# A change to a kernel

A Trainium2 kernel in Tile for eight cores. Each change is traced through the code before it is run; then its result is given, and at the end why.

## The inputs

From the reference program:

~~~python
kernel_name = 'mk_vit_tower_d1_tok_img512_r4_0a3ec5'
~~~

The reference program's inputs, by name, type and shape, before any split over the cores:

~~~text
x: bfloat16 [64, 3, 224, 224]
L0_tok_w: bfloat16 [128, 768]
L0_tok_b: bfloat16 [128]
L0_attn_Wq: bfloat16 [512, 128]
L0_attn_Wkv: bfloat16 [1024, 128]
L0_attn_Wo: bfloat16 [128, 512]
L0_ffn_router_w: bfloat16 [11, 128]
L0_ffn_W1: bfloat16 [6, 128, 341]
L0_ffn_b1: bfloat16 [6, 341]
L0_ffn_W2: bfloat16 [6, 341, 128]
L0_ffn_b2: bfloat16 [6, 128]
~~~

## The kernel

This version passes the check below.

~~~python
from contextlib import ExitStack
import concourse.bass as bass
import concourse.tile as tile
from concourse import mybir
BF = mybir.dt.bfloat16
F32 = mybir.dt.float32
I32 = mybir.dt.int32
ET = mybir.EngineType
U32 = mybir.dt.uint32
AF = mybir.ActivationFunctionType
OP = mybir.AluOpType
AX = mybir.AxisListType
PARTS = [(6,), (5, 1), (4, 2), (4, 1, 1), (3, 3), (3, 2, 1), (3, 1, 1, 1), (2, 2, 2),
         (2, 2, 1, 1), (2, 1, 1, 1, 1), (1, 1, 1, 1, 1, 1)]
ORDER = [0, 1, 2, 3, 4, 5, 7, 8, 6, 9, 10, 11, 12]
PIECES = {
    0: [(0, 0, 4, lambda h: 4 * h, lambda h: 0), (1, 0, 4, lambda h: 4 * h + 2, lambda h: 0)],
    1: [(0, 4, 2, lambda h: 4 * h, lambda h: 4), (1, 4, 2, lambda h: 4 * h + 2, lambda h: 4),
        (0, 6, 2, lambda h: 4 * h + 1, lambda h: 0), (1, 6, 1, lambda h: 3, lambda h: 3),
        (1, 7, 1, lambda h: 3, lambda h: 4 * h)],
    2: [(0, 8, 1, lambda h: 4 * h, lambda h: 6), (1, 8, 1, lambda h: 4 * h + 2, lambda h: 6),
        (0, 9, 4, lambda h: 4 * h + 1, lambda h: 2), (1, 11, 1, lambda h: 4 * h + 1, lambda h: 6),
        (1, 9, 2, lambda h: 3, lambda h: 4 * h + 1)],
    3: [],
}
GROUP = [list(range(8))]
def input_shard_spec():
    return {"x": (None, None, "core_a", "core_b")}
def kernel(tc, ins, outs):
    nc = tc.nc
    ins = {k: v[:] for k, v in ins.items()}
    x = ins["x"]
    out = outs[0][:]
    es = ExitStack()
    def bc(ap, dim, n):
        shp = list(ap.shape)
        shp[dim] = n
        return ap.broadcast_to(shp)
    def after(inst, gate):
        tc.add_manual_dep(inst.ins, gate.ins.name,
                          mybir.DependencyInfo(mybir.DependencyClass.NoSync, mybir.DependencyReason.DATA),
                          reason="one table load")
    with es:
        con = es.enter_context(tc.sbuf_pool(name="con", bufs=1))
        wk = es.enter_context(tc.sbuf_pool(name="wk", bufs=2))
        big = es.enter_context(tc.psum_pool(name="big", bufs=3))
        sm = es.enter_context(tc.psum_pool(name="sm", bufs=2))
        pid = nc.sync.partition_id()
        hb = pid % 2
        xs = con.tile([128, 2, 64, 112], BF, name="xs")
        nc.scalar.preload_act_table_set("natural_log_exp_and_others")
        wt = con.tile([128, 1024], BF, name="wt")
        nc.scalar.dma_start(out=wt[:, 0:768], in_=ins["L0_tok_w"])
        def load_row(c, hf, s, r):
            p0 = hf * 64 + c * 16
            nc.sync.dma_start(out=xs[p0:p0 + 16, s],
                              in_=x[:, c, bass.ds(hb * 64 + r * 16, 16), :].rearrange("b h w -> h b w"))
        for c in range(3):
            load_row(c, 0, 0, 0)
            load_row(c, 0, 1, 2)
        bt = con.tile([128, 128], BF, name="bt")
        nc.scalar.dma_start(out=bt[:], in_=bc(ins["L0_tok_b"].unsqueeze(0), 0, 128))
        wq = con.tile([128, 4, 128], BF, name="wq")
        nc.sync.dma_start(out=wq[:], in_=ins["L0_attn_Wq"].rearrange("(c p) d -> p c d", p=128))
        wkv = con.tile([128, 8, 128], BF, name="wkv")
        nc.sync.dma_start(out=wkv[:], in_=ins["L0_attn_Wkv"].rearrange("(c p) d -> p c d", p=128))
        for c in range(3):
            load_row(c, 1, 0, 1)
        for c in range(3):
            p0 = 64 + c * 16
            nc.sync.dma_start(out=xs[p0:p0 + 16, 1, :, 0:16],
                              in_=x[:, c, 48:64, 48:64].rearrange("b h w -> h b w"))
            nc.sync.dma_start(out=xs[p0:p0 + 16, 1, :, 16:64],
                              in_=x[:, c, 48:64, bass.ds(hb * 64, 48)].rearrange("b h w -> h b w"))
        wo = con.tile([128, 512], BF, name="wo")
        nc.sync.dma_start(out=wo[:], in_=ins["L0_attn_Wo"])
        rw = con.tile([16, 128], BF, name="rw")
        nc.sync.dma_start(out=rw[0:11], in_=ins["L0_ffn_router_w"])
        w1s, w2s, b1s = [], [], []
        SLOT = {0: [(0, 0)], 1: [(0, 1)], 2: [(0, 2), (1, 3)], 3: [(1, 4)], 4: [(1, 5)],
                5: [(1, 6), (2, 7)], 6: [(2, 8)], 7: [(2, 9)]}
        for g in range(2):
            b1r = con.tile([8, 128], BF, name=f"b1r_{g}")
            fb = ins["L0_ffn_b1"][3 * g:3 * g + 3].rearrange("e f -> (e f)")
            nc.vector.memset(b1r[:], 0.0)
            nc.sync.dma_start(out=b1r[0:7], in_=fb[0:896].rearrange("(t p) -> t p", p=128))
            nc.sync.dma_start(out=b1r[7:8, 0:127], in_=fb[896:1023].unsqueeze(0))
            b1s.append(b1r)
        b2b = con.tile([128, 6, 128], BF, name="b2b")
        for g in range(2):
            w1 = con.tile([128, 1024], BF, name=f"w1_{g}")
            nc.vector.memset(w1[:, 1023:1024], 0.0)
            nc.sync.dma_start(out=w1[:, 0:1023].rearrange("p (e f) -> p e f", e=3),
                              in_=ins["L0_ffn_W1"][3 * g:3 * g + 3].rearrange("e d f -> d e f"))
            w2 = con.tile([128, 10, 128], BF, name=f"w2_{g}")
            nc.vector.memset(w2[:, 2:4], 0.0)
            nc.vector.memset(w2[:, 6:8], 0.0)
            nc.vector.memset(w2[:, 9], 0.0)
            f2 = ins["L0_ffn_W2"][3 * g:3 * g + 3].rearrange("e f d -> (e f) d")
            nc.sync.dma_start(out=w2[:, 0:2], in_=f2[0:256].rearrange("(t p) d -> p t d", p=128))
            nc.sync.dma_start(out=w2[0:85, 2], in_=f2[256:341])
            nc.sync.dma_start(out=w2[85:128, 3], in_=f2[341:384])
            nc.sync.dma_start(out=w2[:, 4:6], in_=f2[384:640].rearrange("(t p) d -> p t d", p=128))
            nc.sync.dma_start(out=w2[0:42, 6], in_=f2[640:682])
            nc.sync.dma_start(out=w2[42:128, 7], in_=f2[682:768])
            nc.sync.dma_start(out=w2[:, 8], in_=f2[768:896])
            nc.sync.dma_start(out=w2[0:127, 9], in_=f2[896:1023])
            if g == 0:
                nc.sync.dma_start(out=b2b[:], in_=bc(ins["L0_ffn_b2"].unsqueeze(0), 0, 128))
            w1s.append(w1)
            w2s.append(w2)
        ident = con.tile([128, 128], BF, name="ident")
        nc.gpsimd.memset(ident[:], 0.0)
        nc.gpsimd.affine_select(out=ident[:], in_=ident[:], pattern=[[-1, 128]], compare_op=OP.not_equal,
                                fill=1.0, base=0, channel_multiplier=1)
        nc.vector.memset(wt[:, 768:1024], 0.0)
        mask = con.tile([128, 2, 64], BF, name="mask")
        nc.gpsimd.memset(mask[:], 0.0)
        for tr in range(2):
            sg = 1 if tr else -1
            for X in range(2):
                v = mask[X * 64:X * 64 + 64, tr]
                nc.gpsimd.affine_select(out=v, in_=v, pattern=[[sg, 64]], compare_op=OP.is_ge,
                                        fill=-8.0e6, base=0, channel_multiplier=-sg)
        sel = con.tile([128, 8, 64], BF, name="sel")
        for X in range(2):
            nc.vector.tensor_copy(
                out=sel[X * 64:X * 64 + 64],
                in_=bc(ident[X * 64:X * 64 + 64, X * 64:X * 64 + 8].unsqueeze(2), 2, 64))
        pw = con.tile([128, 11, 6], F32, name="pw")
        nc.vector.memset(pw[:], 0.0)
        for i, p in enumerate(PARTS):
            j = 0
            while j < len(p):
                k = j
                while k < len(p) and p[k] == p[j]:
                    k += 1
                nc.vector.memset(pw[:, i, j:k], p[j] / 6.0)
                j = k
        iota = con.tile([128, 11], F32, name="iota")
        nc.gpsimd.iota(iota[:], pattern=[[1, 11]], base=0, channel_multiplier=0,
                       allow_small_or_imprecise_dtypes=True)
        onesb = con.tile([128, 1], BF, name="onesb")
        nc.vector.memset(onesb[:], 1.0)
        epsb = con.tile([128, 1], F32, name="epsb")
        nc.vector.memset(epsb[:], 1e-5)
        mpads = []
        for i in range(2):
            mp = con.tile([128, 128], BF, name=f"mpad{i}")
            nc.vector.memset(mp[:], 0.0)
            mpads.append(mp)
        vs = con.tile([128, 13, 8, 65], BF, name="vs")
        nc.vector.memset(vs[:, :, :, 64:65], 1.0)
        wtT = con.tile([128, 16, 128], BF, name="wtT")
        pt = big.tile([128, 2048], BF, name="pt", tag="big")
        for pwi in range(16):
            ap = wt[:].rearrange("p (c h w) -> p (c h) w", c=4, h=16)[:, :, pwi]
            for hf in range(2):
                nc.tensor.transpose(pt[hf * 64:hf * 64 + 64, pwi * 128:(pwi + 1) * 128], ap, ident[:])
        wtTf = wtT[:].rearrange("p a b -> p (a b)")
        nc.vector.tensor_copy(out=wtTf[:, 0:1024], in_=pt[:, 0:1024])
        nc.scalar.copy(out=wtTf[:, 1024:2048], in_=pt[:, 1024:2048])
        qkvT = con.tile([128, 12, 128], BF, name="qkvT")
        pt2 = big.tile([128, 2048], BF, name="pt2", tag="big")
        for c in range(12):
            s_ = wq[:, c] if c < 4 else wkv[:, c - 4]
            nc.tensor.transpose(pt2[:, c * 128:(c + 1) * 128], s_, ident[:])
        nc.vector.tensor_copy(out=qkvT[:].rearrange("p a b -> p (a b)"), in_=pt2[:, 0:1536])
        woT = con.tile([128, 4, 128], BF, name="woT")
        rwT = con.tile([128, 2, 16], BF, name="rwT")
        b1T = con.tile([128, 2, 8], F32, name="b1T")
        pt3 = big.tile([128, 2048], BF, name="pt3", tag="big")
        for c in range(4):
            nc.tensor.transpose(pt3[:, c * 128:(c + 1) * 128], wo[:, c * 128:(c + 1) * 128], ident[:])
        nc.tensor.transpose(pt3[:, 512:523], rw[0:11, :], ident[0:11, 0:11])
        for g in range(2):
            nc.tensor.transpose(pt3[:, 528 + 8 * g:536 + 8 * g], b1s[g][:], ident[0:8, 0:8])
        nc.vector.tensor_copy(out=woT[:].rearrange("p a b -> p (a b)"), in_=pt3[:, 0:512])
        nc.vector.tensor_copy(out=rwT[:, 0, 0:11], in_=pt3[:, 512:523])
        nc.vector.tensor_scalar(out=rwT[:, 1, 0:11], in0=pt3[:, 512:523], scalar1=0.5, scalar2=None, op0=OP.mult)
        nc.vector.tensor_copy(out=b1T[:].rearrange("p a b -> p (a b)"), in_=pt3[:, 528:544])
        hs = con.tile([128, 13, 128], F32, name="hs")
        yT = con.tile([128, 1664], BF, name="yT")
        qT = con.tile([128, 4, 1600], BF, name="qT")
        kT = con.tile([128, 4, 1600], BF, name="kT")
        h2 = con.tile([128, 13, 128], F32, name="h2")
        y2T = con.tile([128, 1664], BF, name="y2T")
        chunks = [(0, 4), (4, 8), (8, 12), (12, 13)]
        def npart(pos):
            return 64 if pos == 12 else 128
        gates = []
        def layernorm_T(src, dstT, p0, p1, nm):
            n = p1 - p0
            P = npart(p0)
            st = wk.tile([128, 4, 6], F32, name="st" + nm)
            mv = wk.tile([128, 4, 2], F32, name="mv" + nm)
            for i in range(n):
                nc.vector.bn_stats(out=st[0:P, i], in_=src[0:P, p0 + i])
                nc.vector.bn_aggr(out=mv[0:P, i], in_=st[0:P, i])
            rs = wk.tile([128, 4], F32, name="rs" + nm)
            nc.scalar.activation(rs[0:P, 0:n], mv[0:P, 0:n, 1], AF.Ln, bias=epsb[0:P])
            gates.append(nc.scalar.activation(rs[0:P, 0:n], rs[0:P, 0:n], AF.Exp, scale=-0.5))
            ps = sm.tile([128, 512], BF, name="lnps", tag="sm")
            for i in range(n):
                yb = wk.tile([128, 128], BF, name="yb" + nm, bufs=4)
                nc.gpsimd.tensor_scalar(out=yb[0:P], in0=src[0:P, p0 + i], scalar1=mv[0:P, i, 0:1],
                                        scalar2=rs[0:P, i:i + 1], op0=OP.subtract, op1=OP.mult)
                nc.tensor.transpose(ps[:, i * 128:i * 128 + P], yb[0:P], ident[0:P, 0:P])
            w = n * 128 if P == 128 else 64
            nc.scalar.copy(out=dstT[:, p0 * 128:p0 * 128 + w], in_=ps[:, 0:w])
        def tok_lhs(t, pwi):
            hf = 0 if t < 7 else 64
            xv = xs[hf:hf + 48]
            xm = xv.rearrange("p s b w -> p (s b) w")
            if t <= 10:
                return [(0, 128, xm[:, :, (t % 7) * 16 + pwi])]
            if t == 11:
                return [(0, 64, xm[:, 0:64, 64 + pwi]), (64, 64, xm[:, 0:64, 96 + pwi])]
            return [(0, 64, xm[:, 0:64, 80 + pwi])]
        def embed(p0, p1):
            AB = big.tile([128, 2, 4, 128], F32, name="emb", tag="big")
            place = {}
            cnt = [0, 0]
            for pos in range(p0, p1):
                hfi = 0 if ORDER[pos] < 7 else 1
                place[pos] = (hfi, cnt[hfi])
                cnt[hfi] += 1
            for j in range(4):
                todo = [pos for pos in range(p0, p1) if place[pos][1] == j]
                for pwi in range(16):
                    for pos in todo:
                        t = ORDER[pos]
                        hfi, k = place[pos]
                        for o0, m, lh in tok_lhs(t, pwi):
                            nc.tensor.matmul(AB[o0:o0 + m, hfi, k], lhsT=lh,
                                             rhs=wtT[hfi * 64:hfi * 64 + 48, pwi], start=(pwi == 0), stop=(pwi == 15))
            P = npart(p0)
            q0 = p0
            for hfi in range(2):
                n = cnt[hfi]
                if n:
                    nc.vector.tensor_tensor(out=hs[0:P, q0:q0 + n], in0=AB[0:P, hfi, 0:n],
                                            in1=bc(bt[0:P].unsqueeze(1), 1, n), op=OP.add)
                q0 += n
        def qkv(ci):
            p0, p1 = chunks[ci]
            c0 = p0 * 128
            w = 64 if p0 == 12 else (p1 - p0) * 128
            for i, (dst, b0) in enumerate(((qT, 0), (kT, 4))):
                for cc in range(2):
                    ps = big.tile([128, 2, 512], F32, name="qkps", tag="big")
                    for j in range(2):
                        nc.tensor.matmul(ps[:, j, 0:w], lhsT=qkvT[:, b0 + cc * 2 + j], rhs=yT[:, c0:c0 + w],
                                         start=True, stop=True)
                    nc.scalar.copy(out=dst[:, cc * 2:cc * 2 + 2, c0:c0 + w], in_=ps[:, :, 0:w])
            for pos in range(p0, p1):
                P = npart(pos)
                ps = sm.tile([128, 512], F32, name="vps", tag="sm")
                nc.tensor.matmul(ps[0:P], lhsT=yT[:, pos * 128:pos * 128 + P],
                                 rhs=qkvT[:, 8:12].rearrange("p a b -> p (a b)"), start=True, stop=True)
                eng = nc.vector.tensor_copy if pos % 2 == 0 else nc.scalar.copy
                eng(out=vs[0:P, pos, :, 0:64], in_=ps[0:P].rearrange("p (h d) -> p h d", h=8))
        def attention(gi):
            poss = [2 * gi, 2 * gi + 1] if gi < 6 else [12]
            nt = len(poss)
            Xs = [0, 1] if gi < 6 else [0]
            P = 64 * len(Xs)
            def masks(dst, tr):
                for pi in range(2):
                    for X in Xs:
                        nc.tensor.matmul(dst[X * 64:X * 64 + 64, pi, 0:nt].rearrange("p a b c -> p (a b) c"),
                                         lhsT=ident[pi * 64:pi * 64 + 64, pi * 64:pi * 64 + 64],
                                         rhs=bc(mask[pi * 64:pi * 64 + 64, tr].unsqueeze(1), 1, nt * 4),
                                         start=True, stop=False)
            def prod(dst, a, b, fin):
                for ti, pos in enumerate(poss):
                    for c in range(4):
                        for X in Xs:
                            for pi in range(2):
                                cols = slice(pos * 128 + X * 64, pos * 128 + X * 64 + 64)
                                nc.tensor.matmul(dst[X * 64:X * 64 + 64, pi, ti, c],
                                                 lhsT=a[pi * 64:pi * 64 + 64, c, cols],
                                                 rhs=b[pi * 64:pi * 64 + 64, c, cols], start=False,
                                                 stop=(fin and ti == nt - 1 and c == 3))
            S = big.tile([128, 2, 2, 4, 64], F32, name="S", tag="big")
            masks(S, 0)
            prod(S, qT, kT, True)
            mp = mpads[gi % 2]
            nc.vector.tensor_reduce(out=mp[0:P].rearrange("p (a b) -> p a b", a=2)[:, :, 0:nt * 4],
                                    in_=S[0:P, :, 0:nt].rearrange("p a b c d -> p a (b c) d"),
                                    axis=AX.X, op=OP.max, negate=True)
            ST = big.tile([128, 2, 2, 4, 64], F32, name="ST", tag="big")
            masks(ST, 1)
            prod(ST, kT, qT, False)
            mps = sm.tile([128, 128], BF, name="mps", tag="sm")
            nc.tensor.transpose(mps[:, 0:P], mp[0:P], ident[0:P, 0:P])
            mT = wk.tile([128, 128], BF, name="mT")
            nc.vector.tensor_copy(out=mT[:, 0:P], in_=mps[:, 0:P])
            for ti, pos in enumerate(poss):
                for c in range(4):
                    for X in Xs:
                        for pi in range(2):
                            nc.tensor.matmul(ST[X * 64:X * 64 + 64, pi, ti, c],
                                             lhsT=sel[pi * 64:pi * 64 + 64, ti * 4 + c],
                                             rhs=mT[pi * 64:pi * 64 + 64, X * 64:X * 64 + 64],
                                             start=False, stop=(ti == nt - 1 and c == 3))
            PT = wk.tile([128, 2, 2, 4, 64], BF, name="PT")
            gates.append(nc.scalar.activation(PT[0:P, :, 0:nt].rearrange("p a b c d -> p a (b c) d"),
                                              ST[0:P, :, 0:nt].rearrange("p a b c d -> p a (b c) d"),
                                              AF.Exp, scale=0.125))
            for ti, pos in enumerate(poss):
                O = big.tile([128, 2, 512], F32, name="O", tag="big")
                def pv(X, pi):
                    for c in range(4):
                        yield (O[X * 64:X * 64 + 64, pi, c * 65:c * 65 + 65], PT[X * 64:X * 64 + 64, pi, ti, c],
                               vs[X * 64:X * 64 + 64, pos, 2 * c + pi])
                seq = []
                if len(Xs) == 2:
                    for a, b in zip(pv(0, 0), pv(1, 1)):
                        seq += [a, b]
                    for a, b in zip(pv(1, 0), pv(0, 1)):
                        seq += [a, b]
                else:
                    seq = list(pv(0, 0)) + list(pv(0, 1))
                for o_, l_, r_ in seq:
                    nc.tensor.matmul(o_, lhsT=l_, rhs=r_, start=True, stop=True)
                Ov = O[0:P, :, 0:260].rearrange("p a (c e) -> p a c e", e=65)
                rz = wk.tile([128, 2, 4], F32, name="rz")
                nc.vector.reciprocal(out=rz[0:P], in_=Ov[:, :, :, 64])
                on = wk.tile([128, 4, 2, 64], BF, name="on")
                nc.vector.tensor_tensor(out=on[0:P].rearrange("p c a d -> p a c d"), in0=Ov[:, :, :, 0:64],
                                        in1=bc(rz[0:P].unsqueeze(3), 3, 64), op=OP.mult)
                ops = sm.tile([128, 512], BF, name="ops", tag="sm")
                for c in range(4):
                    nc.tensor.transpose(ops[:, c * 128:c * 128 + P], on[0:P, c].rearrange("p a d -> p (a d)"),
                                        ident[0:P, 0:P])
                oT = wk.tile([128, 4, 128], BF, name="oT")
                nc.scalar.copy(out=oT[:, :, 0:P], in_=ops[:].rearrange("p (c t) -> p c t", c=4)[:, :, 0:P])
                at = sm.tile([128, 128], F32, name="at", tag="sm")
                for c in range(4):
                    nc.tensor.matmul(at[0:P], lhsT=oT[:, c, 0:P], rhs=woT[:, c], start=(c == 0), stop=(c == 3))
                nc.vector.tensor_tensor(out=h2[0:P, pos], in0=at[0:P], in1=hs[0:P, pos], op=OP.add)
        lg4 = con.tile([128, 4, 16], F32, name="lg4")
        nc.vector.memset(lg4[:], 0.0)
        def logits(ci):
            p0, p1 = chunks[ci]
            lgp = sm.tile([128, 16], F32, name="lgp", tag="sm")
            items = [(pos, X) for pos in range(p0, p1) for X in range(npart(pos) // 64)]
            for n, (pos, X) in enumerate(items):
                shared = ORDER[pos] == 7 and X == 1
                c0 = pos * 128 + X * 64
                for dup in range(2):
                    nc.tensor.matmul(lgp[dup * 64:dup * 64 + 64, 0:11], lhsT=y2T[:, c0:c0 + 64],
                                     rhs=rwT[:, 1 if shared else 0, 0:11], start=(n == 0), stop=(n == len(items) - 1))
            nc.vector.tensor_copy(out=lg4[:, ci, 0:11], in_=lgp[:, 0:11])
        def E(ci):
            embed(*chunks[ci])
            layernorm_T(hs, yT, *chunks[ci], "a")
        def A(*gs):
            for g in gs:
                attention(g)
        def L(ci):
            layernorm_T(h2, y2T, *chunks[ci], "b")
            logits(ci)
        E(0)
        qkv(0)
        A(0)
        E(1)
        A(1)
        L(0)
        qkv(1)
        A(2)
        E(3)
        E(2)
        A(3)
        L(1)
        qkv(3)
        qkv(2)
        A(6, 4, 5)
        L(3)
        L(2)
        lg = con.tile([128, 16], F32, name="lg")
        nc.vector.tensor_reduce(out=lg[:], in_=lg4[:].rearrange("p c f -> p f c"), axis=AX.X, op=OP.add)
        lga = con.tile([128, 8, 16], F32, name="lga")
        with tc.collective(replica_groups=GROUP, shared_outs=[lga[:]], sems=1) as cc:
            (recv,) = cc.sems
            inc = cc.remote_dma_broadcast_einops(lga[:], lg[:], remote_sem=recv, repeat="R p f -> S p R f")
            cc.wait_inc(recv, inc, acquire=[lga[:]])
        ls = con.tile([128, 16], F32, name="ls")
        nc.vector.tensor_reduce(out=ls[:], in_=lga[:].rearrange("p r f -> p f r"), axis=AX.X, op=OP.add)
        nc.vector.tensor_scalar(out=ls[:], in0=ls[:], scalar1=1.0 / 196.0, scalar2=None, op0=OP.mult)
        m8 = con.tile([128, 8], F32, name="m8")
        i8 = con.tile([128, 8], U32, name="i8")
        nc.vector.max(out=m8[:], in_=ls[:, 0:11])
        nc.vector.max_index(out=i8[:], in_max=m8[:], in_values=ls[:, 0:11])
        i8f = con.tile([128, 8], F32, name="i8f")
        nc.vector.tensor_copy(out=i8f[:], in_=i8[:])
        dl = con.tile([128, 1], F32, name="dl")
        nc.vector.tensor_tensor(out=dl[:], in0=m8[:, 0:1], in1=m8[:, 1:2], op=OP.subtract)
        th = con.tile([128, 1], F32, name="th")
        gelu_gate = [nc.scalar.activation(th[:], dl[:], AF.Tanh, scale=0.5)]
        w12 = con.tile([128, 2], F32, name="w12")
        nc.vector.tensor_scalar(out=w12[:, 0:1], in0=th[:], scalar1=0.5, scalar2=0.5, op0=OP.mult, op1=OP.add)
        nc.vector.tensor_scalar(out=w12[:, 1:2], in0=th[:], scalar1=-0.5, scalar2=0.5, op0=OP.mult, op1=OP.add)
        oh = con.tile([128, 2, 11], F32, name="oh")
        for k in range(2):
            nc.vector.tensor_scalar(out=oh[:, k], in0=iota[:], scalar1=i8f[:, k:k + 1], scalar2=w12[:, k:k + 1],
                                    op0=OP.is_equal, op1=OP.mult)
        sw = con.tile([128, 11], F32, name="sw")
        nc.vector.tensor_tensor(out=sw[:], in0=oh[:, 0], in1=oh[:, 1], op=OP.add)
        we6 = con.tile([128, 6, 11], F32, name="we6")
        nc.vector.tensor_tensor(out=we6[:], in0=pw[:].rearrange("p a e -> p e a"),
                                in1=bc(sw[:].unsqueeze(1), 1, 6), op=OP.mult)
        we = con.tile([128, 6], F32, name="we")
        nc.vector.tensor_reduce(out=we[:], in_=we6[:], axis=AX.X, op=OP.add)
        nc.vector.scalar_tensor_tensor(out=we[:], in0=we[:], scalar=1e-6, in1=we[:], op0=OP.is_gt, op1=OP.mult)
        any_ = con.tile([128, 1], BF, name="any_")
        nc.vector.tensor_reduce(out=any_[:], in_=we[:, 3:6], axis=AX.X, op=OP.max)
        nps = sm.tile([128, 16], F32, name="nps", tag="sm")
        nc.tensor.matmul(nps[0:1, 0:1], lhsT=any_[:], rhs=onesb[:], start=True, stop=True)
        need_i = con.tile([1, 1], I32, name="need_i")
        nc.vector.tensor_scalar(out=need_i[:], in0=nps[0:1, 0:1], scalar1=0.0, scalar2=None, op0=OP.is_gt)
        wb = con.tile([128, 128], F32, name="wb")
        nc.vector.tensor_scalar(out=wb[:], in0=b2b[:, 0], scalar1=we[:, 0:1], scalar2=None, op0=OP.mult)
        for e in range(1, 6):
            nc.vector.scalar_tensor_tensor(out=wb[:], in0=b2b[:, e], scalar=we[:, e:e + 1], in1=wb[:],
                                           op0=OP.mult, op1=OP.add)
        for p0, p1 in chunks:
            P = npart(p0)
            nc.gpsimd.tensor_tensor(out=h2[0:P, p0:p1], in0=h2[0:P, p0:p1],
                                    in1=bc(wb[0:P].unsqueeze(1), 1, p1 - p0), op=OP.add)
        ob = con.tile([128, 13, 128], BF, name="ob")
        FORDER = [0, 1, 3, 2]
        for inst in gelu_gate:
            for gt_ in gates:
                after(inst, gt_)
        def ffn1(g, ci, gt):
            p0, p1 = chunks[ci]
            c0 = p0 * 128
            w = 64 if p0 == 12 else (p1 - p0) * 128
            for f2_ in range(4):
                ps = big.tile([128, 2, 512], F32, name="f1ps", tag="big")
                for j in range(2):
                    f = f2_ * 2 + j
                    nc.tensor.matmul(ps[:, j, 0:w], lhsT=w1s[g][:, f * 128:(f + 1) * 128], rhs=y2T[:, c0:c0 + w],
                                     start=True, stop=True)
                    a = nc.scalar.activation(gt[:, f, c0:c0 + w], ps[:, j, 0:w], AF.Gelu, bias=b1T[:, g, f:f + 1])
                    if g == 0:
                        for gt_ in gates[-4:]:
                            after(a, gt_)
        def ffn2(g, ci, gt, fin):
            p0, p1 = chunks[ci]
            P = npart(p0)
            nt = p1 - p0
            for e in range(3):
                ps = sm.tile([128, 4, 128], F32, name="f2ps", tag="sm")
                ks = [(f, s) for f in range(8) for (ee, s) in SLOT[f] if ee == e]
                for i in range(nt):
                    for n_, (f, s) in enumerate(ks):
                        nc.tensor.matmul(ps[0:P, i], lhsT=gt[:, f, (p0 + i) * 128:(p0 + i) * 128 + P],
                                         rhs=w2s[g][:, s], start=(n_ == 0), stop=(n_ == len(ks) - 1))
                nc.vector.scalar_tensor_tensor(
                    out=(ob if fin and e == 2 else h2)[0:P, p0:p1], in0=ps[0:P, 0:nt],
                    scalar=we[0:P, 3 * g + e:3 * g + e + 1], in1=h2[0:P, p0:p1], op0=OP.mult, op1=OP.add)
        gt0 = con.tile([128, 8, 1600], BF, name="gt0")
        for ci in FORDER:
            ffn1(0, ci, gt0)
        need = nc.values_load(need_i[0:1, 0:1], engines=(ET.PE, ET.Activation, ET.DVE), min_val=0, max_val=1)
        with tc.If(need != 0, preferred_fallthrough_block=False):
            gt1 = con.tile([128, 8, 1600], BF, name="gt1")
            for ci in FORDER:
                ffn1(1, ci, gt1)
            for ci in FORDER:
                ffn2(1, ci, gt1, False)
        oall = con.tile([128, 8, 13, 128], BF, name="oall")
        nc.vector.memset(ob[64:128, 12], 0.0)
        ov = out.rearrange("b (h w) d -> b h w d", h=14)
        engs = [nc.sync, nc.scalar]
        k = 0
        def store(ranks, X, pos, n, row, col):
            nonlocal k
            b, l, d = 64, len(ranks), 128
            src = oall[X * 64:X * 64 + 64, ranks[0]:ranks[-1] + 1:max(1, ranks[-1] - ranks[0]) if l == 2 else 1,
                       pos:pos + n]
            r0 = ranks[0]
            a, bq, hbm = r0 // 4, (r0 // 2) % 2, r0 % 2
            dr = ov[:, a * 7 + row(hbm), bq * 7 + col(hbm):bq * 7 + col(hbm) + n]
            engs[k % 2].dma_start(out=dr, in_=src[:, 0])
            k += 1
        def stores(ci):
            for a in range(2):
                for bq in range(2):
                    for hbm in range(2):
                        R = [a * 4 + bq * 2 + hbm]
                        for X, pos, n, row, col in PIECES[ci]:
                            if (X, pos) == (1, 6) and hbm == 1:
                                continue
                            store(R, X, pos, n, row, col)
        with tc.collective(replica_groups=GROUP, shared_outs=[oall[:]], sems=3) as cc:
            for si, cis in enumerate(([0], [1], [3, 2])):
                for ci in cis:
                    ffn2(0, ci, gt0, True)
                p0 = chunks[cis[-1]][0]
                p1 = chunks[cis[0]][1]
                inc = cc.remote_dma_broadcast_einops(
                    oall[:, :, p0:p1].rearrange("p r t d -> p r (t d)"),
                    ob[:, p0:p1].rearrange("p t d -> p (t d)"), remote_sem=cc.sems[si], repeat="R p f -> S p R f")
                cc.wait_inc(cc.sems[si], inc, acquire=[oall[:, :, p0:p1]])
                for ci in cis:
                    stores(ci)
~~~

## The check

Each version is built for the chip and then run in the instruction-level simulator with its race detector on. The run must end, and the outputs must be finite and agree with the reference within bounds. A version can fail by a data race, a semaphore race, a deadlock, NaN or inf, wrong values, a read of memory that it has not written, or a refusal by the build. The simulator fills memory that was never written with NaN and refuses most reads of bytes that still belong to an earlier tile. Tile gives a tile its slot at its first write; tiles of one tag take their slots in the order in which the code first writes them, while other ready work may be reordered; a deadlock over slots is found when the kernel is built.

## Change 1, to the kernel above

~~~diff
--- before.py
+++ after.py
@@ -161,24 +161,30 @@
         nc.vector.tensor_copy(out=wtTf[:, 0:1024], in_=pt[:, 0:1024])
         nc.scalar.copy(out=wtTf[:, 1024:2048], in_=pt[:, 1024:2048])
         qkvT = con.tile([128, 12, 128], BF, name="qkvT")
-        pt2 = big.tile([128, 2048], BF, name="pt2", tag="big")
-        for c in range(12):
-            s_ = wq[:, c] if c < 4 else wkv[:, c - 4]
-            nc.tensor.transpose(pt2[:, c * 128:(c + 1) * 128], s_, ident[:])
-        nc.vector.tensor_copy(out=qkvT[:].rearrange("p a b -> p (a b)"), in_=pt2[:, 0:1536])
         woT = con.tile([128, 4, 128], BF, name="woT")
         rwT = con.tile([128, 2, 16], BF, name="rwT")
         b1T = con.tile([128, 2, 8], F32, name="b1T")
-        pt3 = big.tile([128, 2048], BF, name="pt3", tag="big")
-        for c in range(4):
-            nc.tensor.transpose(pt3[:, c * 128:(c + 1) * 128], wo[:, c * 128:(c + 1) * 128], ident[:])
-        nc.tensor.transpose(pt3[:, 512:523], rw[0:11, :], ident[0:11, 0:11])
-        for g in range(2):
-            nc.tensor.transpose(pt3[:, 528 + 8 * g:536 + 8 * g], b1s[g][:], ident[0:8, 0:8])
-        nc.vector.tensor_copy(out=woT[:].rearrange("p a b -> p (a b)"), in_=pt3[:, 0:512])
-        nc.vector.tensor_copy(out=rwT[:, 0, 0:11], in_=pt3[:, 512:523])
-        nc.vector.tensor_scalar(out=rwT[:, 1, 0:11], in0=pt3[:, 512:523], scalar1=0.5, scalar2=None, op0=OP.mult)
-        nc.vector.tensor_copy(out=b1T[:].rearrange("p a b -> p (a b)"), in_=pt3[:, 528:544])
+        def prep_qkv():
+            pt2 = big.tile([128, 2048], BF, name="pt2", tag="big")
+            for c in range(12):
+                s_ = wq[:, c] if c < 4 else wkv[:, c - 4]
+                nc.tensor.transpose(pt2[:, c * 128:(c + 1) * 128], s_, ident[:])
+            q2 = qkvT[:].rearrange("p a b -> p (a b)")
+            nc.vector.tensor_copy(out=q2[:, 0:768], in_=pt2[:, 0:768])
+            nc.scalar.copy(out=q2[:, 768:1536], in_=pt2[:, 768:1536])
+        def prep_wo():
+            pt3 = sm.tile([128, 1024], BF, name="pt3", tag="sm")
+            for c in range(4):
+                nc.tensor.transpose(pt3[:, c * 128:(c + 1) * 128], wo[:, c * 128:(c + 1) * 128], ident[:])
+            nc.vector.tensor_copy(out=woT[:].rearrange("p a b -> p (a b)"), in_=pt3[:, 0:512])
+        def prep_small():
+            pt4 = sm.tile([128, 1024], BF, name="pt4", tag="sm")
+            nc.tensor.transpose(pt4[:, 0:11], rw[0:11, :], ident[0:11, 0:11])
+            for g in range(2):
+                nc.tensor.transpose(pt4[:, 16 + 8 * g:24 + 8 * g], b1s[g][:], ident[0:8, 0:8])
+            nc.vector.tensor_copy(out=rwT[:, 0, 0:11], in_=pt4[:, 0:11])
+            nc.vector.tensor_scalar(out=rwT[:, 1, 0:11], in0=pt4[:, 0:11], scalar1=0.5, scalar2=None, op0=OP.mult)
+            nc.vector.tensor_copy(out=b1T[:].rearrange("p a b -> p (a b)"), in_=pt4[:, 16:32])
         hs = con.tile([128, 13, 128], F32, name="hs")
         yT = con.tile([128, 1664], BF, name="yT")
         qT = con.tile([128, 4, 1600], BF, name="qT")
@@ -200,11 +206,18 @@
             rs = wk.tile([128, 4], F32, name="rs" + nm)
             nc.scalar.activation(rs[0:P, 0:n], mv[0:P, 0:n, 1], AF.Ln, bias=epsb[0:P])
             gates.append(nc.scalar.activation(rs[0:P, 0:n], rs[0:P, 0:n], AF.Exp, scale=-0.5))
+            nb = wk.tile([128, 4], F32, name="nb" + nm)
+            nc.vector.scalar_tensor_tensor(out=nb[0:P, 0:n], in0=mv[0:P, 0:n, 0], scalar=-1.0, in1=rs[0:P, 0:n],
+                                           op0=OP.mult, op1=OP.mult)
             ps = sm.tile([128, 512], BF, name="lnps", tag="sm")
             for i in range(n):
                 yb = wk.tile([128, 128], BF, name="yb" + nm, bufs=4)
-                nc.gpsimd.tensor_scalar(out=yb[0:P], in0=src[0:P, p0 + i], scalar1=mv[0:P, i, 0:1],
-                                        scalar2=rs[0:P, i:i + 1], op0=OP.subtract, op1=OP.mult)
+                if i % 2 == 0:
+                    nc.vector.tensor_scalar(out=yb[0:P], in0=src[0:P, p0 + i], scalar1=mv[0:P, i, 0:1],
+                                            scalar2=rs[0:P, i:i + 1], op0=OP.subtract, op1=OP.mult)
+                else:
+                    nc.scalar.activation(yb[0:P], src[0:P, p0 + i], AF.Identity, scale=rs[0:P, i:i + 1],
+                                         bias=nb[0:P, i:i + 1])
                 nc.tensor.transpose(ps[:, i * 128:i * 128 + P], yb[0:P], ident[0:P, 0:P])
             w = n * 128 if P == 128 else 64
             nc.scalar.copy(out=dstT[:, p0 * 128:p0 * 128 + w], in_=ps[:, 0:w])
@@ -265,13 +278,15 @@
             nt = len(poss)
             Xs = [0, 1] if gi < 6 else [0]
             P = 64 * len(Xs)
-            def masks(dst, tr):
+            def masks(dst, tr, gate=None):
                 for pi in range(2):
                     for X in Xs:
-                        nc.tensor.matmul(dst[X * 64:X * 64 + 64, pi, 0:nt].rearrange("p a b c -> p (a b) c"),
-                                         lhsT=ident[pi * 64:pi * 64 + 64, pi * 64:pi * 64 + 64],
-                                         rhs=bc(mask[pi * 64:pi * 64 + 64, tr].unsqueeze(1), 1, nt * 4),
-                                         start=True, stop=False)
+                        mm = nc.tensor.matmul(dst[X * 64:X * 64 + 64, pi, 0:nt].rearrange("p a b c -> p (a b) c"),
+                                              lhsT=ident[pi * 64:pi * 64 + 64, pi * 64:pi * 64 + 64],
+                                              rhs=bc(mask[pi * 64:pi * 64 + 64, tr].unsqueeze(1), 1, nt * 4),
+                                              start=True, stop=False)
+                        if gate is not None:
+                            after(mm, gate)
             def prod(dst, a, b, fin):
                 for ti, pos in enumerate(poss):
                     for c in range(4):
@@ -289,13 +304,13 @@
             nc.vector.tensor_reduce(out=mp[0:P].rearrange("p (a b) -> p a b", a=2)[:, :, 0:nt * 4],
                                     in_=S[0:P, :, 0:nt].rearrange("p a b c d -> p a (b c) d"),
                                     axis=AX.X, op=OP.max, negate=True)
-            ST = big.tile([128, 2, 2, 4, 64], F32, name="ST", tag="big")
-            masks(ST, 1)
-            prod(ST, kT, qT, False)
             mps = sm.tile([128, 128], BF, name="mps", tag="sm")
             nc.tensor.transpose(mps[:, 0:P], mp[0:P], ident[0:P, 0:P])
             mT = wk.tile([128, 128], BF, name="mT")
-            nc.vector.tensor_copy(out=mT[:, 0:P], in_=mps[:, 0:P])
+            cp = nc.vector.tensor_copy(out=mT[:, 0:P], in_=mps[:, 0:P])
+            ST = big.tile([128, 2, 2, 4, 64], F32, name="ST", tag="big")
+            masks(ST, 1, cp)
+            prod(ST, kT, qT, False)
             for ti, pos in enumerate(poss):
                 for c in range(4):
                     for X in Xs:
@@ -363,20 +378,23 @@
             layernorm_T(h2, y2T, *chunks[ci], "b")
             logits(ci)
         E(0)
+        prep_qkv()
         qkv(0)
         A(0)
+        prep_wo()
         E(1)
         A(1)
-        L(0)
         qkv(1)
         A(2)
         E(3)
         E(2)
         A(3)
-        L(1)
         qkv(3)
         qkv(2)
         A(6, 4, 5)
+        prep_small()
+        L(0)
+        L(1)
         L(3)
         L(2)
         lg = con.tile([128, 16], F32, name="lg")
~~~

### Trace

1. Hunks in order.
 (a) Set-up: `pt2` (tag "big"), its copy split between VectorE and ScalarE, moves into `prep_qkv`. `pt3` moves to tag "sm", [128, 1024] BF, in `prep_wo`. The router and bias transposes move to a new `pt4`, tag "sm", in `prep_small`. The tiles `qkvT`, `woT`, `rwT`, `b1T` are still declared in the same place.
 (b) `layernorm_T`: new tile `nb`; `yb` now comes from VectorE (even i) or ScalarE (odd i) instead of GpSimd.
 (c) `masks` takes a `gate`, with `after(mm, gate)`.
 (d) `attention`: `ST` is formed after `mps`, `mT` and `cp`, with its mask matmuls gated on `cp`.
 (e) Driver: `prep_qkv()` after `E(0)`, `prep_wo()` after `A(0)`, `prep_small()` after `A(6, 4, 5)`; `L(0)` and `L(1)` move behind it.

2. PSUM space. `big` has 3 buffers of 4096 bytes per partition: `pt2` is 2048 × 2 = 4096, `S` is 2·2·4·64·4 = 4096. That is 6 banks. `sm` has 2 buffers; `pt3` and `pt4` are 1024 × 2 = 2048 bytes, one bank each. The total is 8 banks, which is exactly what the memory has. Nothing overflows.

3. `prep_qkv`: columns 0:768 go to `nc.vector.tensor_copy` and 768:1536 to `nc.scalar.copy`. The byte split in `pt2` is at 1536, while a bank boundary falls at 2048, so both engines read bank 0 of `pt2`: VectorE bytes 0–1535, ScalarE bytes 1536–3071. Could that collide? The Trainium skill's PSUM page says two engines reading one bank and quadrant at once collide, even at disjoint columns. Tile, however, serialises any same-bank pair of two engines within one tensor, and both reads go through the one tile `pt2`. The cost is time only.

4. `qkvT`'s readers: `qkv(ci)` uses `qkvT[:, b0 + cc * 2 + j]` and `qkvT[:, 8:12]`. The first call is `qkv(0)`, and the driver reads `E(0)`, `prep_qkv()`, `qkv(0)`. All 12 × 128 = 1536 columns are written before that. Closed by this order.

5. `rwT` and `b1T` readers. `rwT` is read in `logits`, reached only through `L`; all four `L` calls now follow `prep_small()`. `b1T` is read in `ffn1`, later still. In `pt4`, the router transpose fills 0:11; its odd count also zeroes column 11, which nobody reads. The bias transposes fill 16:24 and 24:32, matching `b1T`'s 2 × 8 columns from `pt4[:, 16:32]`. These hold.

6. `woT`'s reader. Which call reads it first? In `attention`: `nc.tensor.matmul(at[0:P], lhsT=oT[:, c, 0:P], rhs=woT[:, c], ...)`, for every position of every group. The driver now runs `E(0)`, `prep_qkv()`, `qkv(0)`, `A(0)`, `prep_wo()`. `A(0)` is `attention(0)` with `poss = [0, 1]`. At pos 0, c = 0 the matmul names `woT[:, 0]`.
 Who has written `woT` by then? Its only writer is `nc.vector.tensor_copy(out=woT[:]..., in_=pt3[:, 0:512])` inside `prep_wo`, a function body that has not yet been called. The `con.tile` line itself writes nothing, and no memset touches `woT`. In the earlier version the copy stood in the set-up code, ahead of `A(0)`.

7. Can reordering rescue step 6? Dependencies are recorded from access history as instructions are traced. With the read traced first, the later copy is a write after a read: it must follow the matmuls of pos 0 and pos 1, c = 0..3, which is eight reads. The scheduler has no edge that would put the copy ahead. `woT` moreover has no slot before its first write, so these eight matmuls name a tile that holds nothing. Whether the builder stops at the read or the simulator meets NaN-filled bytes is not decided by the printed lines; either way the event is a read of a tile never written. If the read ran on, `h2[0:P, 0]` and `h2[0:P, 1]` would be spoiled from there.

8. `masks` with `cp`. Could the gate close a cycle? `cp` needs `mps`, which needs `mp`, which needs `S`'s reduce. `S` needs masks without a gate and `prod`. `ST`'s slot is taken after that; with 3 "big" buffers, `S` is one, and older tiles in the ring have readers that do not depend on `ST`. No edge runs back from `cp` to `ST`. The edge is NoSync, yet the data that needs synchronising, `mT`, is read by the `sel` matmuls with their own tracked dependency.

9. `ST` accumulation. Masks use `start=True` per (X, pi): bank pi, partitions 64X to 64X+63. Each clears only its own bank and two quadrants, then writes nt·4·64 columns (512 for gi 0–5, 256 for gi 6). Products and the `sel` matmuls add with `start=False`. The order within `ST` is unchanged.

10. `layernorm_T`. `nb` = (mean × −1.0) × rs, shape [P, n], from `mv[0:P, 0:n, 0]` and `rs[0:P, 0:n]`, both in SBUF at partition 0, so one quadrant. `AF.Identity` with pointer scale `rs` and bias `nb` gives x·rs − mean·rs, the same as (x − mean)·rs. `nb` is written before the odd-i reads. For n = 1 (chunk 3, P = 64) only the VectorE branch runs. `yb` has bufs=4 and its reader is the transpose. The skill's ScalarE page lists identity among functions in every table set as filler.

11. `gates[-4:]` now holds the Exp of `L(0)`, `L(1)`, `L(3)`, `L(2)`. All are traced before the `ffn1` activations, so those edges point forward. `lg4[:, ci]` is a separate column block per chunk, so the order of the `L` calls does not alter the sum.

12. Weighing. Space, slots, the ScalarE branch and the `ST` gate raise no fault. The certain fault is step 6: `attention(0)` multiplies by `woT` before `prep_wo()` writes it, on every schedule. The forecast is that the version fails on a read of memory that was never written, met at the first `at` matmul of position 0. A NaN downstream or a builder refusal would be secondary names for the same event.

Verdict before the run: it reads memory that it has not written, or goes out of bounds (chance of passing: 3 in 100).

### Result

The version read memory that it had not written, or went out of bounds.

~~~text
concourse.bass_interp.WorkerFailure: Worker process crashed during simulation: 1 (exit code 1), 2 (exit code 1), 3 (exit code 1), 4 (exit code 1), 5 (exit code 1), 6 (exit code 1), 7 (exit code 1), 8 (exit code 1)
Worker 1 raised RuntimeError: Attempt to read data for sbuf tensor woT_270 (id: 32) accessed memory that's uninitialized
(The other workers' errors are in this exception's `raised`, and on stderr.)
~~~

## Trying a fix

Step 6 of the trace found this fault. The message names `woT_270`, the tile `woT`: `attention(0)` reads `woT[:, c]` in its `at` matmuls, while the driver calls `prep_wo()` only after `A(0)`. Workers 1 to 8 all crashed; worker 1's error is the one printed. The call has to precede `A(0)`.

~~~diff
--- before.py
+++ after.py
@@ -381,6 +381,6 @@
         prep_qkv()
         qkv(0)
+        prep_wo()
         A(0)
-        prep_wo()
         E(1)
         A(1)
~~~

With `prep_wo()` ahead of `A(0)`, the copy writes all 512 columns of `woT` before the first `at` matmul is traced. `prep_qkv()` and `prep_small()` already precede their readers. `pt3` takes one 2048-byte `sm` buffer, released by its copy, so the total stays at 8 banks. The remaining risk lies in parts the failed run never reached: the `Identity` branch, the late `L` calls and the gates on `cp`, which could close a cycle with slot order. Chance of passing: 88 in 100.

The patched version passed the check.

The run confirms the move: the version with `prep_wo()` before `A(0)` passes; it was not run on a chip. It cures the fault and gives up only the placing of `prep_wo()` behind `A(0)`. A call before `qkv(0)` would order it too. The forecast's "parts the failed run never reached" is false for the `Identity` branch and the first `cp` gate: the `at` operands of `attention(0)` depend on both. A deadlock over slots is found when the kernel is built, and the failed version was built and simulated, so its gates on `cp` closed no such cycle.

## Why change 1 failed

The deciding rule, that most reads of memory not yet written are refused, the `at` matmul's read of `woT` here among them, comes from the check and the message. Before the change the copy into `woT` stood in the set-up code, so every `at` matmul was traced after it and depended on it.

On a chip (not run) harm would follow: the output projection of positions 0 and 1 would multiply by leftover SBUF contents and spoil `h2`.

The trace in hindsight. Step 6 decided it, and step 7 shows that reordering cannot rescue the read. The recount of eight reads, 2 positions times 4 values of `c`, holds.

Step 7 left open whether the builder or the simulator would stop; the result settles that the simulator did.

Step 3 names the shared bank rightly but gives ScalarE too wide a range in it, in "both engines read bank 0 of `pt2`: VectorE bytes 0–1535, ScalarE bytes 1536–3071": the ranges are each engine's whole read. ScalarE's bytes 2048–3071 lie in bank 1; only its bytes 1536–2047 lie in bank 0, which VectorE also reads. Its conclusion, that Tile serialises the shared bank, stands.

To carry over. When set-up code is moved into helper functions called later, find for each tile the helper writes the first call that reads it, through every nested function, and check that the helper's call comes before it in the driver.
